# A change to a kernel

A Trainium2 kernel in raw Bass. Each change is traced through the code before it is run; then its result is given, and at the end why.

## The inputs

From the reference program:

~~~python
kernel_name = 'mk_perceiver_d2_seqx_r4_5500a8'
~~~

The reference program's inputs, by name, type and shape:

~~~text
x: float32 [8, 64, 256]
ctx_768: float32 [8, 1601, 192]
L0_xattn_Wq: float32 [256, 256]
L0_xattn_bq: float32 [256]
L0_xattn_Wk: float32 [192, 256]
L0_xattn_bk: float32 [256]
L0_xattn_Wv: float32 [192, 256]
L0_xattn_bv: float32 [256]
L0_xattn_Wo: float32 [256, 256]
L0_xattn_bo: float32 [256]
L0_xattn_ln_gamma: float32 [256]
L0_xattn_ln_beta: float32 [256]
L0_attn_gamma: float32 [256]
L0_attn_w_q: float32 [256, 1024]
L0_attn_w_kv: float32 [256, 2048]
L0_attn_null_kv: float32 [16, 4, 64]
L0_attn_q_scale: float32 [64]
L0_attn_k_scale: float32 [64]
L0_attn_w_out: float32 [1024, 256]
L0_ffn_ln_w: float32 [256]
L0_ffn_ln_b: float32 [256]
L0_ffn_router_w: float32 [256, 8]
L0_ffn_gate_w: float32 [8, 256, 512]
L0_ffn_up_w: float32 [8, 256, 512]
L0_ffn_down_w: float32 [8, 512, 256]
L0_ffn_sh_gate: float32 [256, 512]
L0_ffn_sh_up: float32 [256, 512]
L0_ffn_sh_down: float32 [512, 256]
L1_xattn_g_x: float32 [256]
L1_xattn_b_x: float32 [256]
L1_xattn_g_c: float32 [192]
L1_xattn_b_c: float32 [192]
L1_xattn_Wq: float32 [256, 1024]
L1_xattn_Wk: float32 [192, 1024]
L1_xattn_Wv: float32 [192, 1024]
L1_xattn_Wo: float32 [1024, 256]
L1_attn_Wq: float32 [256, 1024]
L1_attn_Wk: float32 [256, 1024]
L1_attn_Wv: float32 [256, 1024]
L1_attn_W_pre_th: float32 [16, 16]
L1_attn_W_post_th: float32 [16, 16]
L1_attn_mem_k: float32 [16, 4, 64]
L1_attn_mem_v: float32 [16, 4, 64]
L1_attn_head_scale_params: float32 [1, 16, 1, 1]
L1_attn_Wg: float32 [256, 1024]
L1_attn_bg: float32 [1024]
L1_attn_Wo: float32 [1024, 256]
L1_ffn_gate_w: float32 [8, 256]
L1_ffn_w1: float32 [8, 1024, 256]
L1_ffn_w2: float32 [8, 256, 1024]
~~~

## The kernel

This version passes the check below. Parts that the changes do not touch are left out, as marked.

~~~python
from contextlib import ExitStack
import concourse.bass as bass
from concourse import mybir
F32 = mybir.dt.float32
F16 = mybir.dt.float16
U32 = mybir.dt.uint32
ALU = mybir.AluOpType
ACT = mybir.ActivationFunctionType
AX = mybir.AxisListType
P = 128
B, N, D = 8, 64, 256
TOK = B * N
TT = TOK // P
DC = D // P
M, CD = 1601, 192
KT = -(-M // P)
MP = KT * P
# ... lines 18 to 20 left out
E = 8
# ... lines 22 to 25 left out
        self.sem, self.names, self.said = sem, names.split(), 0
# ... lines 27 to 30 left out
    def at(self, name, turn=0):
        return turn * len(self.names) + self.names.index(name) + 1
class Count:
    def __init__(self, sem, each, primed=0):
        self.sem, self.each, self.primed = sem, each, primed
    def at(self, turn, k):
        return turn * self.each + (k + 1 + self.primed)
def wait_apart(eng, sem, value, spare):
    eng.wait_ge(sem, value)
# ... lines 40 to 46 stand in the diff
    ins.then_inc(steps.done(f"{tag}_stats"), 1)
    dve.wait_ge(steps.sem, steps.at(f"{tag}_stats"))
# ... lines 49 to 54 stand in the diff
                                ALU.subtract, ALU.mult)
    ins.then_inc(steps.done(tag), 1)
    dve.wait_ge(steps.sem, steps.at(tag))
def layer_norm_root(pool, steps, roots, tag, work, minus_half):
    stats, aggr, rstd = work
    pool.wait_ge(steps.sem, steps.at(f"{tag}_aggr"))
    pool.tensor_scalar(rstd[:, :], aggr[:, :, 1], EPS, None, ALU.add).then_inc(roots.done(f"{tag}_var"), 1)
    pool.wait_ge(roots.sem, roots.at(f"{tag}_var"))
    pool.tensor_tensor(rstd[:, :], rstd[:, :], minus_half, ALU.pow).then_inc(roots.done(tag), 1)
# ... lines 64 to 66 left out
        sb = lambda name, shape, dt=F32: ctx.enter_context(nc.sbuf_tensor(name, shape, dt))
# ... lines 68 to 72 left out
        self.ident = sb("ident", [P, P])
# ... lines 74 to 76 left out
        self.norm_work = (sb("ln_stats", [P, TT, 6]), sb("ln_aggr", [P, TT, 2]), sb("ln_rstd", [P, TT]))
    def sem(self, name):
        self.sems.append(self.nc.alloc_semaphore(name=name))
        return self.sems[-1]
# ... lines 81 to 84 left out
def stage_load(core):
    nc, d = core.nc, core.dram
    loaded, made = core.sem("load_loaded"), core.sem("load_made")
    with nc.Block() as block:
        @block.sync
        def _(sp):
            sp.dma_start(core.x[:, :, :], d["x"].rearrange("(a b) n d -> (b n) a d", b=2)).then_inc(loaded, 16)
            sp.dma_start(core.ident[:, :], d["c_ident"]).then_inc(loaded, 16)
            sp.wait_ge(loaded, 32)
        @block.vector
        def _(dve):
            dve.memset(core.ones[:, :], 1.0)
            dve.memset(core.minus_half[:, :], -0.5)
            dve.wait_ge(loaded, 32)
            dve.tensor_copy(core.ident16[:, :], core.ident[:, :]).then_inc(made, 1)
def stage_store(core):
    nc, d = core.nc, core.dram
    stored = core.sem("stored")
    with nc.Block() as block:
        @block.sync
# ... lines 105 to 111 stand in the diff
        sb = lambda name, shape, dt=F32: ctx.enter_context(nc.sbuf_tensor(f"{tag}_{name}", shape, dt))
        g, b = sb("gamma", [P, DC]), sb("beta", [P, DC])
        psT = ctx.enter_context(nc.psum_tensor(f"{tag}_psT", [P, DC, TOK], F32))
        loaded = core.sem(f"{tag}_loaded")
        n_loads = DC * sum(v is not None for v in (gamma, beta))
        names = norm_steps("outer")
        if inner:
            names += " " + ("kept " if keep else "") + norm_steps("inner")
        vec = Steps(core.sem(f"{tag}_vector"), names)
        pe_s = Steps(core.sem(f"{tag}_tensor"), "transposed0 transposed1")
        roots = Steps(core.sem(f"{tag}_roots"), "outer_var outer" + (" inner_var inner" if inner else ""))
        last = vec.names[-1]
        done = core.sem(f"{tag}_evacuated")
        with nc.Block() as block:
            @block.sync
            def _(sp):
                for name, columns in ((gamma, g), (beta, b)):
                    for c in range(DC if name else 0):
                        sp.dma_start(columns[:, c:c + 1], d[name].rearrange("(c p o) -> c p o", p=P, o=1)[c])\
                            .then_inc(loaded, 16)
                prefetch(sp)
            @block.gpsimd
            def _(pool):
                for which in roots.names[1::2]:
                    layer_norm_root(pool, vec, roots, which, core.norm_work, core.minus_half[:, 0:TT])
                if pool_beside:
                    pool_beside(pool, lambda eng: eng.wait_ge(vec.sem, vec.at(last)))
            @block.vector
            def _(dve):
                layer_norm(dve, vec, roots, "outer", core.y, core.x, core.norm_work)
                if inner:
                    if keep:
# ... lines 144 to 150 stand in the diff
                        more = (b[:, c:c + 1], ALU.mult, ALU.add) if beta else (None, ALU.mult)
                        dve.tensor_scalar(core.yT[:, c, :], psT[:, c, :], g[:, c:c + 1], *more).then_inc(done, 1)
                else:
                    dve.wait_ge(pe_s.sem, pe_s.at("transposed0"))
                    dve.tensor_copy(core.yT[:, 0, :], psT[:, 0, :]).then_inc(done, 1)
            @block.scalar
            def _(act):
                if act_beside:
                    act_beside(act, lambda eng: eng.wait_ge(vec.sem, vec.at(last)))
                if not inner:
                    act.wait_ge(pe_s.sem, pe_s.at("transposed1"))
                    act.activation(core.yT[:, 1, :], psT[:, 1, :], ACT.Copy).then_inc(done, 1)
            @block.tensor
            def _(pe):
                pe.wait_ge(vec.sem, vec.at(last))
                for c in range(DC):
                    for t in range(TT):
                        ins = pe.transpose(psT[:, c, t * P:(t + 1) * P], core.y[:, t, c * P:(c + 1) * P],
                                           core.ident[:, :])
                    ins.then_inc(pe_s.done(f"transposed{c}"), 1)
def stage_l0_cross(core, norm):
    nc, d = core.nc, core.dram
    HD = D // H
# ... lines 174 to 178 left out
    halves = [slice(0, N), slice(N, P)]
    quarters = [slice(32 * k, 32 * k + 32) for k in range(HQ)]
    with ExitStack() as ctx:
        sb = lambda name, shape, dt=F32: ctx.enter_context(nc.sbuf_tensor(f"l0x_{name}", shape, dt))
        sem = lambda name: core.sem(f"l0x_{name}")
# ... lines 184 to 186 left out
        rows = sb("rows", [1, 2, D])
# ... lines 188 to 221 left out
        def load_chunk(sp, b, k):
            cols, src = of_chunk(k), d["c_ctxT"][b, :, :]
# ... lines 224 to 226 left out
        def prefetch(sp):
# ... lines 228 to 255 left out
        out_taken, moved, inverse, normed = sem("out_taken"), sem("moved"), sem("inverse"), sem("normed")
# ... lines 257 to 262 left out
        with ExitStack() as pctx, nc.Block() as block:
# ... lines 264 to 269 left out
            def _(sp):
# ... lines 271 to 282 left out
                for k, q in enumerate(quarters):
                    src = d["c_l0x_wo"].rearrange("(k t p) h n -> t h p k n", t=2, p=HD)[k // 2, k % 2]
# ... lines 285 to 294 left out
            def _(pool):
# ... lines 296 to 305 left out
                def root(g):
# ... lines 307 to 338 left out
            def _(pe):
# ... lines 340 to 363 left out
                def score(g):
# ... lines 365 to 377 left out
                def weigh(g):
# ... lines 379 to 558 left out
                    dve.wait_ge(ln_root.sem, ln_root.at("root", t))
# ... lines 560 to 575 left out
                dve.tensor_copy(biash[64:97, :], bias[64:97, :]).then_inc(setup.done("w_hi"), 1)
                take_query(0)
                sum_squares(0)
                dve.wait_ge(setup.sem, setup.at("w_hi"))
                dve.tensor_tensor(wAl[:, :], wA[:, :], wAh[:, :], ALU.subtract).then_inc(setup.done("w_lo"), 1)
# ... lines 581 to 649 left out
def stage_l0_self(core, norm):
    nc, d = core.nc, core.dram
    DH = 64
    NN = 2
    J = NN + N
    PR = H // 2
    W = H * DH
    halves = [slice(0, N), slice(N, P)]
    place = lambda h: h % 2 * PR + h // 2
    with ExitStack() as ctx:
        sb = lambda name, shape, dt=F32: ctx.enter_context(nc.sbuf_tensor(f"l0a_{name}", shape, dt))
        pb = lambda name, shape: ctx.enter_context(nc.psum_tensor(f"l0a_{name}", shape, F32))
        sem = lambda name: core.sem(f"l0a_{name}")
        w = sb("w", [P, DC, 3 * W])
        wo = sb("wo", [P, PR, D])
        scale = sb("scale", [P, 2])
# ... lines 666 to 677 left out
        qkT = sb("qkT", [P, 2, PR, P])
# ... lines 679 to 691 left out
        roots = Steps(sem("roots"), "norms")
# ... lines 693 to 700 left out
        def prefetch(sp):
# ... lines 702 to 719 left out
        with nc.Block() as block:
            @block.gpsimd
            def _(pool):
                pool.wait_ge(setup.sem, setup.at("guarded"))
                pool.tensor_tensor(nss[:, :], nss[:, :], core.minus_half[0:2 * H, 0:1], ALU.pow).then_inc(setup_root, 1)
                def root(j):
                    pool.wait_ge(vecA.sem, vecA.at("guarded", j))
                    pool.tensor_tensor(ss[:, :, :], ss[:, :, :],
                                       core.minus_half[:, 0:2 * H].rearrange("p (a h) -> p a h", a=2), ALU.pow)\
                        .then_inc(roots.done("norms"), 1)
                turns(pool, root, lambda i, more=False: root(i + 1), lambda i: None)
            @block.tensor
            def _(pe):
# ... lines 733 to 752 left out
                    pe.wait_ge(vecA.sem, vecA.at("normed", j))
# ... lines 754 to 760 left out
                def score(i):
# ... lines 762 to 780 left out
                def weigh(i):
                    pe.wait_ge(actB.sem, actB.at("eT", i))
                    pe.wait_ge(actA.sem, actA.at("v", i))
                    for bank in range(2):
                        pe.matmul(psS[:, bank, :], nT[:, :], nv[:, bank * 512:(bank + 1) * 512], start=True, stop=False,
                                  skip_group_check=True)
                        for h in range(8 * bank, 8 * bank + 8):
                            for half in halves:
                                ins = pe.matmul(psS[half, bank, (h % 8) * DH:(h % 8 + 1) * DH], eT[half, place(h), :],
                                                v[half, h * DH:(h + 1) * DH], start=False, stop=(h % 8 == 7),
                                                skip_group_check=True)
                    ins.then_inc(peB.done("out"), 1)
# ... lines 793 to 883 left out
                    dve.tensor_scalar(nk[:, :], nk[:, :], nss[:, 0:1], None, ALU.mult).then_inc(setup.done("normed"), 1)
                    dve.wait_ge(setup.sem, setup.at("normed"))
# ... lines 886 to 962 left out
def stage_experts(core, norm, tag, router, weights, chunks, gated, keep_top):
    nc, d = core.nc, core.dram
    FIRST = (2 if gated else 1) * DC * P
    WC = FIRST + D
    UN = 4
    SUB = chunks // UN
    SHARED = 1 if gated else 0
    ND = (TOK - 1) * keep_top // P
    NB = E + ND
# ... lines 972 to 978 stand in the diff
        sem = lambda name: core.sem(f"{tag}_{name}")
# ... lines 980 to 984 left out
        before = sb("before", [P, E + 1, E * 3])
# ... lines 986 to 999 left out
        share, score = sb("share", [P, 2, TT]), sb("score", [P, TT])
# ... lines 1001 to 1004 left out
            gate = sb("gate", [P, NB])
# ... lines 1006 to 1012 stand in the diff
        gh, gl = sb("gh", [P, 2, DC, P], F16), sb("gl", [P, 2, DC, P], F16)
        hh, hl = sb("hh", [P, 2, HW], F16), sb("hl", [P, 2, HW], F16)
        oh, ol = sb("oh", [P, 2, D], F16), sb("ol", [P, 2, D], F16)
        w32 = sb("w32", [P, RING, SUB * WC])
# ... lines 1017 to 1023 stand in the diff
            " hots diff" + places + " plus_one inverse share weights1 weights2 weights weights_hi weights_lo"
            " passed owner owner_u owner_hot"))
        pe_s = Steps(sem("route_tensor"), "logits ranks rows")
        act_s = Steps(sem("route_scalar"), "exp rows")
        x_hi, x_lo, y_scaled, y_hi, y_lo = sem("x_hi"), sem("x_lo"), sem("y_scaled"), sem("y_hi"), sem("y_lo")
        slotted, slot_added = sem("slotted"), sem("slot_added")
        tokened, token_added = sem("tokened"), sem("token_added")
        gathered, gather_hi, gather_lo = sem("gathered"), sem("gather_hi"), sem("gather_lo")
        gates_in, gated_in = sem("gates_in"), sem("gated_in")
# ... lines 1033 to 1042 stand in the diff
            sp.dma_start(w32[:, u % RING, :].rearrange("p (s n) -> p s n", n=WC),
                         d[weights][which, r * SUB:(r + 1) * SUB, :, :].rearrange("s p n -> p s n"))\
                .then_inc(w_loaded[u % RING], 16)
        def unit(u, shared_w, routed_w):
            e, r = u // UN, u % UN
            w, first = (shared_w, r * SUB) if e < SHARED else (routed_w, (e - SHARED) * chunks + r * SUB)
            return w[:, first:first + SUB, :].rearrange("p s n -> p (s n)")
# ... lines 1050 to 1065 stand in the diff
            if gated:
                sp.dma_start(gamma[:, :], d["L0_ffn_ln_w"].partition_broadcast(P)).then_inc(rows_loaded, 16)
                sp.dma_start(beta[:, :], d["L0_ffn_ln_b"].partition_broadcast(P)).then_inc(rows_loaded, 16)
            for u in range(RING):
                load_unit(sp, u)
        def pool_beside(pool, normed):
# ... lines 1072 to 1079 left out
            fill(before[:, :, :], [[1, E + 1], [-1, E], [0, 3]])
            fill(slots[:, :], [[1, NB * P]]).then_inc(made, 1)
# ... lines 1082 to 1101 stand in the diff
            psY = pctx.enter_context(nc.psum_tensor(f"{tag}_psY", [P, 512], F32))
            psA = pctx.enter_context(nc.psum_tensor(f"{tag}_psA", [P, TT, D], F32))
# ... lines 1104 to 1109 left out
            @block.sync
            def _(sp):
# ... lines 1112 to 1137 stand in the diff
                def clear(ps):
                    for bank in range(2):
# ... lines 1140 to 1161 left out
                def rows():
# ... lines 1163 to 1167 left out
                    ins.then_inc(pe_s.done("rows"), 1)
                def gather(j):
                    q, cols = j // 2, slice(j % 2 * P, j % 2 * P + P)
                    if j == 0:
                        pe.wait_ge(y_lo, 1)
                        if keep_top == 2:
                            pe.wait_ge(act_s.sem, act_s.at("rows"))
# ... lines 1175 to 1240 left out
                            pe.wait_ge(act_s.sem, act_s.at("rows"))
# ... lines 1242 to 1285 left out
            def _(act):
# ... lines 1287 to 1289 left out
                def hidden_hi(n):
                    if n >= 2:
                        act.wait_ge(down_done, n - 1)
                    if gated:
                        act.wait_ge(hidden, n + 1)
                        act.activation(hh[:, n % 2, :], hm[:, n % 2, :], ACT.Copy).then_inc(hid_hi, 1)
# ... lines 1296 to 1299 left out
                def take_gather_hi(j):
# ... lines 1301 to 1303 left out
                    act.activation(gh[:, j % 2, :, :].rearrange("p c s -> p (c s)"), psG, ACT.Copy).then_inc(gather_hi, 1)
                def take_out_hi(j):
# ... lines 1306 to 1312 left out
                    else:
                        act.activation(oh[:, j % 2, :], psY[:, 0:D], ACT.Copy).then_inc(out_hi, 1)
# ... lines 1315 to 1317 left out
                def take_rows():
                    act.wait_ge(pe_s.sem, pe_s.at("rows"))
                    for k in range(keep_top):
                        ins = act.activation(pos_row[:, k, :], psRow[k][:, :], ACT.Copy)
                    ins.then_inc(act_s.done("rows"), 1)
                if gated:
                    for c in range(DC):
                        act.activation(xh[:, c, :], core.yT[:, c, :], ACT.Copy).then_inc(x_hi, 1)
                else:
                    for u in range(EARLY_HI, RING):
                        split_hi(act, u)
                exp_share()
                if not gated:
                    take_rows()
                    take_gather_hi(0)
                for n in range(STEPS):
                    units = SPLIT_HI.get(n, [])
# ... lines 1335 to 1346 stand in the diff
                    for u in units[1:2]:
# ... lines 1348 to 1354 left out
            def _(dve):
                def hidden_units(n):
                    s = n % 2
                    if n >= 2:
                        dve.wait_ge(hid_lo, n - 1)
                    dve.wait_ge(silued, n + 1)
                    dve.tensor_tensor(hm[:, s, :], psH[:, s, 1, :], sg[:, s, :], ALU.mult).then_inc(hidden, 1)
                def hidden_lo(n):
                    s = n % 2
                    dve.wait_ge(hid_hi, n + 1)
                    if gated:
                        dve.wait_ge(hidden, n + 1)
                        dve.tensor_tensor(hl[:, s, :], hm[:, s, :], hh[:, s, :], ALU.subtract).then_inc(hid_lo, 1)
                    else:
                        ins = dve.scalar_tensor_tensor(hl[:, s, :], psH[:, s, :, :].rearrange("p i m -> p (i m)"), 0.0,
                                                       hh[:, s, :], ALU.max, ALU.subtract)
                        ins.then_inc(hid_lo, 1)
                def take_gather_lo(j):
                    dve.wait_ge(gather_hi, j + 1)
                    dve.tensor_tensor(gl[:, j % 2, :, :].rearrange("p c s -> p (c s)"), psG,
                                      gh[:, j % 2, :, :].rearrange("p c s -> p (c s)"), ALU.subtract).then_inc(gather_lo, 1)
                def take_out_lo(j):
# ... lines 1377 to 1381 left out
                    else:
                        dve.tensor_tensor(ol[:, j % 2, :], ps, oh[:, j % 2, :], ALU.subtract).then_inc(out_lo, 1)
                def gate_of(j):
# ... lines 1385 to 1387 left out
                    else:
                        dve.tensor_tensor(gates[:, :, :], psGate[:, j, :, :],
                                          owner_hot[:, j - E, None, :].to_broadcast([P, 2, E]), ALU.mult).then_inc(gates_in, 1)
# ... lines 1391 to 1409 left out
                        dve.wait_ge(act_s.sem, act_s.at("rows"))
# ... lines 1411 to 1420 left out
                def choose():
# ... lines 1422 to 1445 left out
                def weigh():
# ... lines 1447 to 1465 left out
                def find_places():
                    dve.wait_ge(pe_s.sem, pe_s.at("ranks"))
                    dve.tensor_tensor(over[:, :, :], psCount[:, :, None].to_broadcast([P, E, 3]),
                                      full[:, None, :].to_broadcast([P, E, 3]), ALU.is_gt).then_inc(vec.done("over"), 1)
# ... lines 1470 to 1494 left out
                def find_owners():
                    dve.tensor_tensor(passed[:, :, :], extra[:, None, 1:E + 1].to_broadcast([P, ND, E]), nth[:, :, :], ALU.is_le)\
# ... lines 1497 to 1501 left out
                    if keep_top == 2:
                        dve.tensor_tensor(owner_hot[:, :, :], iota[:, None, :].to_broadcast([P, ND, E]),
# ... lines 1504 to 1532 stand in the diff
                    j = n - NSH
                    if not (gated and n == 0):
                        if gated:
                            hidden_units(n)
                        split_some(units[0:2])
# ... lines 1538 to 1543 stand in the diff
                        if keep_top == 2:
                            gate_of(j + 1)
                    split_some(units[2:])
# ... lines 1547 to 1556 left out
def stage_l1_self(core, norm):
    nc, d = core.nc, core.dram
    DH, NM = 64, 4
    J = NM + N
    DROPPED = J - 64
    PR = H // 2
    W = H * DH
    U = P // 8
    UH = U // 2
    QK_SCALE = 10.0
    halves = [slice(0, N), slice(N, P)]
    with ExitStack() as ctx:
        sb = lambda name, shape, dt=F32: ctx.enter_context(nc.sbuf_tensor(f"l1a_{name}", shape, dt))
        pb = lambda name, shape: ctx.enter_context(nc.psum_tensor(f"l1a_{name}", shape, F32))
        sem = lambda name: core.sem(f"l1a_{name}")
# ... lines 1572 to 1575 left out
        wpre, wpost = sb("wpre", [P, P]), sb("wpost", [P, P])
# ... lines 1577 to 1585 left out
        qkT = sb("qkT", [P, 2, PR, P])
        sT, sTm = sb("sT", [P, N, H]), sb("sTm", [P, P, H])
# ... lines 1588 to 1602 left out
        roots = Steps(sem("roots"), "norms")
# ... lines 1604 to 1611 left out
        def prefetch(sp):
# ... lines 1613 to 1630 left out
        psA, psB = pb("psA", [P, 4, 512]), pb("psB", [P, 4, 512])
        psA_blocks = psA[:, :, :].rearrange("p a (b q) -> p (a b) q", q=P)
        psB_blocks = psB[:, :, :].rearrange("p a (b q) -> p (a b) q", q=P)
        quarter = lambda k: slice(32 * k, 32 * k + NM)
        with nc.Block() as block:
            @block.gpsimd
            def _(pool):
                pool.wait_ge(setup.sem, setup.at("guarded"))
                pool.tensor_tensor(mss[:, :], mss[:, :], core.minus_half[0:H * NM, 0:1], ALU.pow).then_inc(setup_root, 1)
                def root(j):
                    pool.wait_ge(vecA.sem, vecA.at("guarded", j))
                    pool.tensor_tensor(ss[:, :, :], ss[:, :, :],
                                       core.minus_half[:, 0:2 * H].rearrange("p (a h) -> p a h", a=2), ALU.pow)\
                        .then_inc(roots.done("norms"), 1)
                turns(pool, root, lambda i, more=False: root(i + 1), lambda i: None)
            @block.tensor
            def _(pe):
# ... lines 1648 to 1661 left out
                def transpose_qk(j):
                    pe.wait_ge(actA.sem, actA.at("v", j))
                    pe.wait_ge(vecA.sem, vecA.at("normed", j))
                    for a in range(2):
                        for pr in range(PR):
                            ins = pe.transpose(psA_blocks[:, a * PR + pr, :],
                                               qk[:, a, 2 * pr:2 * pr + 2, :].rearrange("p h k -> p (h k)"),
                                               core.ident[:, :])
                    ins.then_inc(peA.done("qkT"), 1)
                def project_vg(j):
                    pe.wait_ge(actA.sem, actA.at("qk", j))
                    project(range(4, 8)).then_inc(peA.done("vg"), 1)
                def score(i):
# ... lines 1675 to 1696 stand in the diff
                                        memrows[:, :], start=True, stop=True)
                    ins.then_inc(peB.done("r"), 1)
                def mix(i):
                    pe.wait_ge(vecB.sem, vecB.at("r", i))
                    pe.wait_ge(actB.sem, actB.at("rm", i))
                    for a in range(4):
                        ins = pe.matmul(psB[:, a, 0:U // 4 * J], wpre[:, :],
                                        r[:, a * 4:(a + 1) * 4, :].rearrange("p u j -> p (u j)"), start=True, stop=True)
# ... lines 1705 to 1714 stand in the diff
                    pe.wait_ge(vecA.sem, vecA.at("v", i))
                    pe.wait_ge(actB.sem, actB.at("aTm", i))
                    for h in range(H):
                        pe.matmul(psB[:, 2 + h // 8, h % 8 * DH:(h % 8 + 1) * DH], aTm[:, h, :], mv[:, h, :],
                                  start=(h % 8 == 0), stop=False, skip_group_check=True)
                    for h in range(H):
                        for half in halves:
                            ins = pe.matmul(psB[half, 2 + h // 8, h % 8 * DH:(h % 8 + 1) * DH], aT[half, h, :],
                                            v[half, h * DH:(h + 1) * DH], start=False, stop=(h % 8 == 7),
                                            skip_group_check=True)
                    ins.then_inc(peB.done("out"), 1)
# ... lines 1726 to 1736 left out
                def first(j):
# ... lines 1738 to 1740 left out
                    pe.transpose(psB[:, 0, 0:H * NM], mk[:, :], core.ident[0:H * NM, 0:H * NM]).then_inc(setup_T, 1)
# ... lines 1742 to 1767 left out
            def _(act):
# ... lines 1769 to 1775 left out
                    act.wait_ge(peA.sem, peA.at("qkT", j))
# ... lines 1777 to 1786 left out
                    act.wait_ge(peB.sem, peB.at("sT", i))
# ... lines 1788 to 1793 left out
                def take_rm(i):
                    act.wait_ge(peB.sem, peB.at("r", i))
                    act.activation(r[:, :, 0:NM], psB[:, 2, 0:U * NM].rearrange("p (u m) -> p u m", m=NM), ACT.Copy,
                                   scale=QK_SCALE).then_inc(actB.done("rm"), 1)
# ... lines 1798 to 1873 left out
                    dve.wait_ge(peB.sem, peB.at("sT", i))
# ... lines 1875 to 1968 left out
def stage_l1_cross(core, norm):
    nc, d = core.nc, core.dram
    DH = 64
    W = H * DH
    PR = H // 2
# ... lines 1974 to 1977 left out
    halves = [slice(0, N), slice(N, P)]
# ... lines 1979 to 1985 left out
    with ExitStack() as ctx:
        sb = lambda name, shape, dt=F32, to=ctx: to.enter_context(nc.sbuf_tensor(f"l1x_{name}", shape, dt))
        sem = lambda name: core.sem(f"l1x_{name}")
# ... lines 1989 to 1999 left out
        def load_context(sp, j, part):
            tiles = slice(0, SPLIT) if part == 0 else slice(SPLIT, KT)
            src = d["c_ctx"][j, :, :] if isinstance(j, int) else d["c_ctx"][bass.ds(j, 1), :, :].rearrange("a n k -> (a n) k")
# ... lines 2003 to 2016 left out
        def root(pool, m, j):
# ... lines 2018 to 2023 left out
        with ExitStack() as inner:
# ... lines 2025 to 2027 left out
            def prefetch(sp):
# ... lines 2029 to 2040 left out
            with nc.Block() as block:
                @block.gpsimd
                def _(pool):
                    for m in range(KT):
                        root(pool, m, 0)
                @block.tensor
                def _(pe):
# ... lines 2048 to 2053 left out
                    for h in range(H):
                        pr = h // 2
# ... lines 2056 to 2065 left out
                def _(act):
                    for pr in range(PR):
                        act.wait_ge(q_done, pr + 1)
                        for odd, r in enumerate(halves):
                            ins = act.activation(qT[r, pr, odd, :], psQ[r, pr, :], ACT.Copy)
                        ins.then_inc(q_taken, 1)
                    for h in range(H):
                        cols = slice(h * N, (h + 1) * N)
                        act.wait_ge(folded, h + 1)
                        if h == 0:
                            act.wait_ge(gscaled, 1)
                        for ab, q in enumerate((qAh, qSB)):
                            ins = act.activation(q[:, 0:B, cols], psF[:, h % 4, ab, :].rearrange("p (b q) -> p b q", q=N),
                                                 ACT.Copy, scale=gscale[:, ab:ab + 1])
                        ins.then_inc(q_hi, 1)
# ... lines 2081 to 2117 left out
        for main in (False, True):
            name = "loop" if main else "first"
            with ExitStack() as pctx, nc.Block() as block:
# ... lines 2121 to 2127 left out
                          m_names(main), banks[1])
                def turns(eng, body):
# ... lines 2130 to 2139 stand in the diff
                        sp.wait_ge(c_lo.sem, c_lo.at(0, SPLIT - 1))
                        load_context(sp, 1, 0)
# ... lines 2142 to 2148 stand in the diff
                        load_context(sp, b + 2, 1)
                @block.gpsimd
                def _(pool):
                    def body(b, j, slot, turn):
                        for n in range(KT):
                            for m in tiles(n):
                                root(pool, m, j)
                    if main:
                        turns(pool, body)
                @block.tensor
                def _(pe):
# ... lines 2160 to 2183 left out
                    def spread_shift(j, turn):
                        pe.wait_ge(shifted.sem, shifted.at(j, 0))
                        for c, bank in enumerate((bM, bT)):
                            ps = bank.bank(f"sh{c}")
                            pe.wait_ge(bank.taken, bank.free(f"sh{c}", turn))
# ... lines 2189 to 2192 left out
                    def score(n, c, b, s):
# ... lines 2194 to 2204 left out
                    def weigh(n, c, b, s):
                        keys, e = (P if n < KT - 1 else TAIL), (s + n) % 2
                        pe.wait_ge(e_split.sem, e_split.at(b, 2 * n + c))
                        if n == 0 and c == 0:
                            pe.wait_ge(out_taken.sem, out_taken.at(b, -1))
                        for g in range(4 * c, 4 * c + 4):
                            cols, o = slice(g * P, (g + 1) * P), g // 2 * 512 + g % 2 * VW
                            first = n == 0 and g % 2 == 0
                            pe.matmul(psO[:, o:o + VW], eh[0:keys, e, cols], ch[0:keys, s, n, 0:VW],
                                      start=first, stop=False, skip_group_check=True)
                            pe.matmul(psO[:, o + 1:o + VW], eh[0:keys, e, cols], cl[0:keys, s, n, :],
                                      start=False, stop=False, skip_group_check=True)
                            ins = pe.matmul(psO[:, o:o + VW], el[0:keys, e, cols], ch[0:keys, s, n, 0:VW],
                                            start=False, stop=(n == KT - 1), skip_group_check=True)
                        if c == 1:
                            ins.then_inc(weighed.sem, 1)
                    def body(b, j, slot, turn):
                        s = 1 - slot
                        for n in range(KT if main else KT + 2):
                            ms, ts = m_jobs(n, main), t_jobs(n, main)
                            work = []
                            if main:
                                work = [(score, n, 0), (score, n, 1)] + ([(weigh, n - 1, 0), (weigh, n - 1, 1)] if n else [])
# ... lines 2228 to 2244 left out
                def _(act):
# ... lines 2246 to 2258 left out
                    def body(b, j, slot, turn):
# ... lines 2260 to 2281 left out
                def _(dve):
# ... lines 2283 to 2299 left out
                    def body(b, j, slot, turn):
# ... lines 2301 to 2358 left out
        with ExitStack() as pctx, nc.Block() as block:
# ... lines 2360 to 2363 left out
            def _(sp):
                sp.dma_start(wvA[:, :], d["L1_xattn_Wv"][0:P, :]).then_inc(wv_loaded, 16)
                for half in halves:
                    sp.dma_start(wvB[half, :], d["L1_xattn_Wv"][P:CD, :]).then_inc(wv_loaded, 16)
                sp.dma_start(wo[:, :, :], d["L1_xattn_Wo"].rearrange("(c p) n -> p c n", p=P)).then_inc(wo_loaded, 16)
# ... lines 2369 to 2371 left out
            def _(pe):
# ... lines 2373 to 2380 left out
                def values(g):
# ... lines 2382 to 2388 left out
                    rows = halves[g % 2]
# ... lines 2390 to 2417 left out
            def take_job(eng, k):
                kind, g = JOBS[k]
                eng.wait_ge(turned, k + 1)
                dst, c = (aTA[:, g % 2], 0) if kind == "A" else (aTB[:, g // 2 % 2], 1)
# ... lines 2422 to 2425 left out
            def _(act):
                def take(k):
                    dst, src, c = take_job(act, k)
                    for hh in range(2):
                        ins = act.activation(dst[:, hh, :, :], src[:, hh, :, :], ACT.Identity,
                                             scale=gcol[:, c:c + 1], bias=bcol[:, c:c + 1])
# ... lines 2432 to 2465 left out
def norm(core, tag, inner=None):
    return lambda prefetch, **beside: stage_norm(core, tag, inner, prefetch, **beside)
# ... lines 2468 to 2478 left out
        core = Core(nc, ctx, dram)
# ... lines 2480 to 2491 left out
    rows, cols = np.arange(N)[:, None], np.arange(N + 2)[None, :]
# ... lines 2493 to 2510 left out
    rows = np.zeros((B + 1, MP, CD), np.float32)
# ... lines 2512 to 2523 left out
        e, _, f = w.shape
        return w.reshape(e, DC, P, f // P, P).transpose(0, 3, 2, 1, 4).reshape(e, f // P, P, DC * P)
    def last(w):
        e, f, _ = w.shape
# ... lines 2528 to 2562 left out
~~~

## The check

Each version is built for the chip and then run in the instruction-level simulator with its race detector on. The run must end, and the outputs must be finite and agree with the reference within bounds. A version can fail by a data race, a semaphore race, a deadlock, NaN or inf, wrong values, a read of memory that it has not written, or a refusal by the build. The simulator fills memory that was never written with NaN and refuses most reads of bytes that still belong to an earlier tile.

## Change 1, to the kernel above

~~~diff
--- before.py
+++ after.py
@@ -40,7 +40,7 @@
     eng.sem_inc(spare, 1)
 def norm_steps(tag):
     return f"{tag}_stats {tag}_aggr {tag}"
-def layer_norm(dve, steps, roots, tag, dst, src, work):
+def layer_norm(dve, steps, roots, tag, dst, src, work, beside=None):
     stats, aggr, rstd = work
     for t in range(TT):
         ins = dve.bn_stats(stats[:, t, :], src[:, t, :])
@@ -49,6 +49,8 @@
     for t in range(TT):
         ins = dve.bn_aggr(aggr[:, t, :], stats[:, t, :])
     ins.then_inc(steps.done(f"{tag}_aggr"), 1)
+    if beside:
+        beside(dve, "root")
     dve.wait_ge(roots.sem, roots.at(tag))
     for t in range(TT):
         ins = dve.tensor_scalar(dst[:, t, :], src[:, t, :], aggr[:, t, 0:1], rstd[:, t:t + 1],
@@ -105,7 +107,7 @@
         def _(sp):
             sp.dma_start(d["out"].rearrange("(a b) n d -> (b n) a d", b=2), core.x[:, :, :]).then_inc(stored, 16)
             sp.wait_ge(stored, 16)
-def stage_norm(core, tag, inner, prefetch, pool_beside=None, act_beside=None):
+def stage_norm(core, tag, inner, prefetch, pool_beside=None, act_beside=None, dve_beside=None):
     nc, d = core.nc, core.dram
     gamma, beta, keep = inner or (None, None, False)
     with ExitStack() as ctx:
@@ -144,7 +146,10 @@
                         dve.tensor_tensor(core.x[:, :, :], core.x[:, :, :], core.y[:, :, :], ALU.add)\
                            .then_inc(vec.done("kept"), 1)
                         dve.wait_ge(vec.sem, vec.at("kept"))
-                    layer_norm(dve, vec, roots, "inner", core.y, core.y, core.norm_work)
+                    layer_norm(dve, vec, roots, "inner", core.y, core.y, core.norm_work, dve_beside)
+                if dve_beside:
+                    dve_beside(dve, "transposes")
+                if inner:
                     dve.wait_ge(loaded, 16 * n_loads)
                     for c in range(DC):
                         dve.wait_ge(pe_s.sem, pe_s.at(f"transposed{c}"))
@@ -972,7 +977,7 @@
     STEPS = SHARED * chunks + NB
     NSH = SHARED * chunks
     UNITS = (E + SHARED) * UN
-    RING = 14 if gated else 6
+    RING = 13 if gated else 6
     HW = 512 if gated else 1024
     with ExitStack() as ctx:
         sb = lambda name, shape, dt=F32: ctx.enter_context(nc.sbuf_tensor(f"{tag}_{name}", shape, dt))
@@ -1006,7 +1011,7 @@
         yh, yl = sb("yh", [P, TT, D], F16), sb("yl", [P, TT, D], F16)
         if gated:
             xh, xl = sb("xh", [P, DC, TOK], F16), sb("xl", [P, DC, TOK], F16)
-            gamma, beta = sb("gamma_rows", [P, D]), sb("beta_rows", [P, D])
+            gamma, beta, y2 = sb("gamma_rows", [P, D]), sb("beta_rows", [P, D]), sb("y2", [P, TT, D])
             sg, hm = sb("sg", [P, 2, HW]), sb("hm", [P, 2, HW])
             sh, sl = sb("sh", [P, chunks, WC], F16), sb("sl", [P, chunks, WC], F16)
         to_slots, to_tokens = sb("to_slots", [P, 2, TT, 2 * P], F16), sb("to_tokens", [P, 2, TOK], F16)
@@ -1017,7 +1022,7 @@
         wh, wl = sb("wh", [P, E * chunks, WC], F16), sb("wl", [P, E * chunks, WC], F16)
         loaded, rows_loaded, made, zeroed = sem("loaded"), sem("rows_loaded"), sem("made"), sem("zeroed")
         w_loaded = [sem(f"w_loaded{r}") for r in range(RING)]
-        w_hi, w_lo_vector, w_lo_pool = sem("w_hi"), sem("w_lo_vector"), sem("w_lo_pool")
+        w_hi, w_lo = sem("w_hi"), sem("w_lo")
         places = " over over_before extra step_up place_up place place_sum chosen pos pos16"
         vec = Steps(sem("route_vector"), "logits best index indexf hot" + (
             " diff plus_one inverse" + places + " passed owner owner_u" if gated else
@@ -1033,10 +1038,8 @@
         up_done, silued, hidden, hid_hi, hid_lo, down_done = [sem(n) for n in
                                                                ("up_done", "silued", "hidden", "hid_hi", "hid_lo", "down_done")]
         out_hi, out_lo, combined, summed = sem("out_hi"), sem("out_lo"), sem("combined"), sem("summed")
-        by_pool = lambda u: u < SHARED * UN or u % 2 == 1
-        nth_lo = lambda u: sum(by_pool(v) == by_pool(u) for v in range(u + 1))
         def lo_done(eng, u):
-            eng.wait_ge(w_lo_pool if by_pool(u) else w_lo_vector, nth_lo(u))
+            eng.wait_ge(w_lo, u + 1)
         def load_unit(sp, u):
             e, r = u // UN, u % UN
             which = e - SHARED if e >= SHARED else E
@@ -1050,16 +1053,16 @@
         def split_hi(act, u):
             act.wait_ge(w_loaded[u % RING], u // RING * 16 + 16)
             act.activation(unit(u, sh if gated else None, wh), w32[:, u % RING, :], ACT.Copy).then_inc(w_hi, 1)
-        def split_lo(eng, u):
-            eng.wait_ge(w_hi, u + 1)
-            eng.tensor_tensor(unit(u, sl if gated else None, wl), w32[:, u % RING, :], unit(u, sh if gated else None, wh),
-                              ALU.subtract).then_inc(w_lo_pool if by_pool(u) else w_lo_vector, 1)
+        def split_lo(dve, u):
+            dve.wait_ge(w_hi, u + 1)
+            dve.tensor_tensor(unit(u, sl if gated else None, wl), w32[:, u % RING, :], unit(u, sh if gated else None, wh),
+                              ALU.subtract).then_inc(w_lo, 1)
         if gated:
-            EARLY_HI, EARLY_LO = 2 * UN, UN
-            SPLIT_HI = {n: list(range((n + 2) * UN, (n + 3) * UN)) for n in range(E - 1)}
-            SPLIT_LO = {n: list(range(n * UN, (n + 1) * UN)) for n in range(1, E + 1)}
+            EARLY_HI = 2 * UN
+            SPLIT_HI = {n: list(range(n * UN, (n + 1) * UN)) for n in range(2, E + 1)}
+            SPLIT_LO = {1: [3, 4], 2: [5, 6], 3: [7]} | {n: list(range(4 * n - 8, 4 * n - 4)) for n in range(4, 11)}
         else:
-            EARLY_HI, EARLY_LO = 2, 2
+            EARLY_HI = 2
             SPLIT_HI = SPLIT_LO = {n: list(range(5 * n + 6, min(5 * n + 11, UNITS))) for n in range(6)}
         def prefetch(sp):
             sp.dma_start(rw[:, :, :], d[router].rearrange("(c p) e -> p c e", p=P)).then_inc(loaded, 16)
@@ -1082,20 +1085,22 @@
             pool.wait_ge(made, 1)
             pool.tensor_scalar(before[:, :, :], before[:, :, :], 0.0, None, ALU.is_gt)
             pool.tensor_scalar(earlier[:, :], slots[:, 0:P], slot_of[:, 0:1], None, ALU.is_gt).then_inc(made, 1)
-            for u in range(EARLY_LO):
-                if by_pool(u):
-                    split_lo(pool, u)
-            if not gated:
-                normed(pool)
-                pool.wait_ge(y_hi, 1)
-                pool.tensor_tensor(yl[:, :, :], core.y[:, :, :], yh[:, :, :], ALU.subtract).then_inc(y_lo, 1)
         def act_beside(act, normed):
             for u in range(EARLY_HI):
                 split_hi(act, u)
             if not gated:
                 normed(act)
                 act.activation(yh[:, :, :], core.y[:, :, :], ACT.Copy).then_inc(y_hi, 1)
-        norm(prefetch, pool_beside=pool_beside, act_beside=act_beside)
+        def dve_beside(dve, where):
+            if where == "root":
+                split_lo(dve, 0)
+            elif gated:
+                dve.wait_ge(rows_loaded, 32)
+                dve.tensor_tensor(y2[:, :, :], core.y[:, :, :], gamma[:, None, :].to_broadcast([P, TT, D]), ALU.mult)\
+                   .then_inc(y_scaled, 1)
+            else:
+                split_lo(dve, 0)
+        norm(prefetch, pool_beside=pool_beside, act_beside=act_beside, dve_beside=dve_beside)
         with ExitStack() as pctx, nc.Block() as block:
             psH = pctx.enter_context(nc.psum_tensor(f"{tag}_psH", [P, 2, 2, 512], F32))
             psX = pctx.enter_context(nc.psum_tensor(f"{tag}_psX", [P, 512], F32))
@@ -1112,26 +1117,6 @@
                 for u in range(RING, UNITS):
                     lo_done(sp, u - RING)
                     load_unit(sp, u)
-            @block.gpsimd
-            def _(pool):
-                if gated:
-                    pool.wait_ge(rows_loaded, 32)
-                    pool.tensor_tensor(core.y[:, :, :], core.y[:, :, :], gamma[:, None, :].to_broadcast([P, TT, D]),
-                                       ALU.mult).then_inc(y_scaled, 1)
-                    pool.wait_ge(y_scaled, 1)
-                    pool.tensor_tensor(core.y[:, :, :], core.y[:, :, :], beta[:, None, :].to_broadcast([P, TT, D]),
-                                       ALU.add).then_inc(y_scaled, 1)
-                    pool.wait_ge(vec.sem, vec.at("inverse"))
-                    pool.wait_ge(y_scaled, 2)
-                    for t in range(TT):
-                        ins = pool.tensor_scalar(core.y[:, t, :], core.y[:, t, :], score[:, t:t + 1], None, ALU.mult)
-                    ins.then_inc(y_scaled, 1)
-                    split_lo(pool, EARLY_LO + 1)
-                    pool.wait_ge(y_hi, 1)
-                    pool.tensor_tensor(yl[:, :, :], core.y[:, :, :], yh[:, :, :], ALU.subtract).then_inc(y_lo, 1)
-                for u in range(EARLY_LO + (2 if gated else 0), UNITS):
-                    if by_pool(u):
-                        split_lo(pool, u)
             @block.tensor
             def _(pe):
                 owners = {}
@@ -1335,12 +1320,16 @@
                     j = n - NSH
                     if gated:
                         activate(n)
+                    if gated and n == 0:
+                        act.wait_ge(vec.sem, vec.at("inverse"))
+                        act.wait_ge(y_scaled, 2)
+                        for t in range(TT):
+                            ins = act.activation(yh[:, t, :], y2[:, t, :], ACT.Copy, scale=score[:, t:t + 1])
+                        ins.then_inc(y_hi, 1)
                     for u in units[0:1]:
                         split_hi(act, u)
                     hidden_hi(n)
                     if gated and n == 1:
-                        act.wait_ge(y_scaled, 3)
-                        act.activation(yh[:, :, :], core.y[:, :, :], ACT.Copy).then_inc(y_hi, 1)
                         take_rows()
                     if 0 <= j + 1 < NB:
                         take_gather_hi(j + 1)
@@ -1504,29 +1493,44 @@
                                           owner[:, :, None].to_broadcast([P, ND, E]), ALU.is_equal).then_inc(vec.done("owner_hot"), 1)
                 def split_some(units):
                     for u in units:
-                        if not by_pool(u):
-                            split_lo(dve, u)
+                        split_lo(dve, u)
+                def tokens_lo():
+                    dve.wait_ge(y_hi, 1)
+                    if gated:
+                        for t in range(TT):
+                            ins = dve.scalar_tensor_tensor(yl[:, t, :], y2[:, t, :], score[:, t:t + 1], yh[:, t, :],
+                                                           ALU.mult, ALU.subtract)
+                        ins.then_inc(y_lo, 1)
+                    else:
+                        dve.tensor_tensor(yl[:, :, :], core.y[:, :, :], yh[:, :, :], ALU.subtract).then_inc(y_lo, 1)
                 dve.memset(zeros[:, :], 0.0)
                 dve.memset(ones16[:, :], 1.0).then_inc(zeroed, 1)
                 if gated:
                     for c in range(DC):
                         dve.wait_ge(x_hi, c + 1)
                         dve.tensor_tensor(xl[:, c, :], core.yT[:, c, :], xh[:, c, :], ALU.subtract).then_inc(x_lo, 1)
+                    choose()
+                    split_some([1])
+                    weigh()
+                    dve.wait_ge(y_scaled, 1)
+                    dve.tensor_tensor(y2[:, :, :], y2[:, :, :], beta[:, None, :].to_broadcast([P, TT, D]), ALU.add)\
+                       .then_inc(y_scaled, 1)
+                    hidden_units(0)
+                    find_places()
+                    hidden_lo(0)
+                    split_some([2])
+                    tokens_lo()
                 else:
-                    split_some(range(EARLY_LO))
-                choose()
-                if gated:
-                    weigh()
-                    hidden_units(0)
-                    hidden_lo(0)
-                find_places()
-                if not gated:
+                    tokens_lo()
+                    choose()
+                    split_some([1])
+                    find_places()
                     slot_matrix(0)
                     weigh()
-                    split_some(range(EARLY_LO, UN))
+                    split_some([2, 3])
                     take_gather_lo(0)
                     gate_of(0)
-                    split_some(range(UN, RING))
+                    split_some([4, 5])
                     find_owners()
                 for n in range(STEPS):
                     units = SPLIT_LO.get(n, [])
@@ -1538,6 +1542,7 @@
                         hidden_lo(n)
                     if gated and n == 1:
                         slot_matrix(0)
+                    if gated and n == 4:
                         find_owners()
                     if 0 <= j + 1 < NB:
                         take_gather_lo(j + 1)
@@ -1675,22 +1680,24 @@
                     pe.wait_ge(setup.sem, setup.at("mkT"))
                     wait_apart(pe, actA.sem, actA.at("qkT", i), core.spare)
                     for pr in range(PR):
+                        for half in halves:
+                            for odd, rows in enumerate(halves):
+                                pe.matmul(psB[half, odd, pr * N:(pr + 1) * N], qkT[rows, 1, pr, half],
+                                          qkT[rows, 0, pr, half], start=True, stop=True)
+                    for pr in range(PR):
                         for odd, rows in enumerate(halves):
                             h = 2 * pr + odd
-                            for half in halves:
-                                pe.matmul(psB[half, odd, pr * N:(pr + 1) * N], qkT[rows, 1, pr, half],
-                                          qkT[rows, 0, pr, half], start=True, stop=True)
                             ins = pe.matmul(psB[quarter(h // 4), 2 + odd, pr % 2 * P:(pr % 2 + 1) * P],
                                             mkT[rows, h * NM:(h + 1) * NM], qkT[rows, 0, pr, :], start=True, stop=True)
                     ins.then_inc(peB.done("sT"), 1)
                 def to_rows(i):
                     pe.wait_ge(vecB.sem, vecB.at("sT", i))
                     pe.wait_ge(actB.sem, actB.at("sTm", i))
-                    for u in range(U):
-                        half, at = halves[u // UH], u % UH
-                        pe.matmul(psB[:, u // UH, at * N:(at + 1) * N],
-                                  sT[half, at * 8:(at + 1) * 8, :].rearrange("j q h -> j (q h)"),
-                                  core.ident[half, half], start=True, stop=True)
+                    for at in range(UH):
+                        for k, half in enumerate(halves):
+                            pe.matmul(psB[:, k, at * N:(at + 1) * N],
+                                      sT[half, at * 8:(at + 1) * 8, :].rearrange("j q h -> j (q h)"),
+                                      core.ident[half, half], start=True, stop=True)
                     for u in range(U):
                         ins = pe.matmul(psB[:, 2, u * NM:(u + 1) * NM],
                                         sTm[:, u * 8:(u + 1) * 8, :].rearrange("j q h -> j (q h)"),
@@ -1705,10 +1712,13 @@
                     ins.then_inc(peB.done("mixed"), 1)
                 def mix_back(i):
                     pe.wait_ge(vecB.sem, vecB.at("e", i))
-                    for u in range(U):
-                        pe.matmul(psB_blocks[halves[u // UH], u % UH, :], e[:, u, NM:J], wpost[:, :], start=True, stop=True)
-                        ins = pe.matmul(psB[quarter(u // 4), 2, u % 4 * P:(u % 4 + 1) * P], e[:, u, 0:NM], wpost[:, :],
-                                        start=True, stop=True)
+                    for at in range(UH):
+                        for k, half in enumerate(halves):
+                            pe.matmul(psB_blocks[half, at, :], e[:, k * UH + at, NM:J], wpost[:, :], start=True, stop=True)
+                    for at in range(U // 4):
+                        for k in range(4):
+                            ins = pe.matmul(psB[quarter(k), 2, at * P:(at + 1) * P], e[:, k * U // 4 + at, 0:NM],
+                                            wpost[:, :], start=True, stop=True)
                     ins.then_inc(peB.done("aT"), 1)
                 def weigh(i):
                     pe.wait_ge(vecB.sem, vecB.at("aT", i))
@@ -2130,10 +2140,8 @@
                     if not main:
                         body(None, 0, 0, 0)
                         return
-                    with eng.Fori(0, B // 2) as i:
-                        for s in range(2):
-                            b = i * 2 + s
-                            body(b, i * 2 + (s + 1), 1 - s, b)
+                    for b in range(B):
+                        body(b, b + 1, (b + 1) % 2, b)
                 @block.sync
                 def _(sp):
                     if not main:
@@ -2142,7 +2150,7 @@
                         sp.wait_ge(c_lo.sem, c_lo.at(0, KT - 1))
                         load_context(sp, 1, 1)
                         return
-                    with sp.Fori(0, B - 1) as b:
+                    for b in range(B - 1):
                         sp.wait_ge(c_lo.sem, c_lo.at(b, KT + SPLIT - 1))
                         load_context(sp, b + 2, 0)
                         sp.wait_ge(c_lo.sem, c_lo.at(b, KT + KT - 1))
~~~

### Trace

1. Hunks in order.
 - `layer_norm`/`stage_norm`: a DVE callback at "root" (inner norm only) and at "transposes".
 - `stage_experts`: `RING` 14 to 13 when gated; new SBUF tile `y2`.
 - `w_lo` replaces the two split semaphores; all `split_lo` work goes to DVE.
 - `SPLIT_HI`/`SPLIT_LO` tables change; the Pool block is removed.
 - `yh` is made by ACT at n == 0 from `y2` and `score`; `yl` by DVE `tokens_lo`.
 - DVE order changes; `find_owners` moves to n == 4.
 - `stage_l1_self`: matmul order in `score`, `to_rows`, `mix_back`, banks 0 to 3 of `psB`.
 - `stage_l1_cross`: hardware loops become Python loops.

2. Does the single `w_lo` count match unit order? `lo_done` waits `w_lo >= u + 1`, so DVE must split 0, 1, 2, ... in order. Gated: 0 at "root", `split_some([1])` after `choose()`, `split_some([2])`, then n=1: 3,4; n=2: 5,6; n=3: 7; n=4: `range(8, 12)`; n=10: `range(32, 36)`. UNITS = 9*4 = 36, so the last is 35. Within a step `units[0:2]` precedes `units[2:]`. Non-gated: 0 at "transposes", 1, then 2,3, then 4,5, then n=0: 6..10, n=5: 31 of 32. One writer, an unbroken sequence.

3. Does `w_hi` agree? Gated `EARLY_HI = 8` gives 0..7; n=2 gives 8..11; n=8 gives 32..35. Each `split_lo` waits `w_hi >= u + 1`, and ACT is the only writer. ACT's n=2 comes before DVE's n=4. Closed.

4. Is "root" called exactly once for the gated stage? `layer_norm(... "inner", ..., dve_beside)` is the only place passing it, so it needs `inner`. The gated stage applies `L0_ffn_ln_w` itself to `core.y`, which fits an inner norm whose gamma and beta go to `yT`. The non-gated callback splits unit 0 in its `else`, and splits it once only if `inner` is absent. The registration lines are left out; the callback's shape agrees with both.

5. Can DVE block at "root"? `split_lo(0)` waits `w_hi >= 1`; `act_beside` runs first on ACT and waits only for `w_loaded`, filled by `prefetch(sp)`. SP's gamma/beta loads before it wait for nothing. ACT does not wait for DVE until after its splits. No cycle.

6. Ring of 13: unit u goes to slot u % 13 after `lo_done(sp, u - RING)`; the wait in `split_hi` is `u // RING * 16 + 16`. Unit 13 waits for lo(0). Units 20..23 (ACT n=5) wait for lo(7..10); lo(10) is in DVE's n=4 tail, before any DVE need of ACT's n=5. Units 32..35 (ACT n=8) wait for lo(19..22), lo(22) at DVE n=7. DVE runs one step ahead of the need. The overwrite of `w32` is ordered after both readers, since lo follows hi.

7. Does DVE deliver in time for PE? Shared step n uses unit n (chunks 4 by the 512-wide HW, SUB 1). Unit 3 is split at n=1, before step 3. Expert 0 uses 4..7, finished at n=3 right after `hidden_units(3)`, which needs only the up product of step 3. Expert 7, step 11, has 32..35 at n=10. Each split precedes the DVE waits on the step that uses it. Non-gated: expert n+1 needs up to unit 4n+7, and step n first splits 5n+6 and 5n+7. Ring 6 there: ACT n=0 loads up to unit 10 need lo(4), split before the loop. Closed.

8. `y2` ordering. First write: DVE multiply at "transposes", after `dve.wait_ge(steps.sem, steps.at(tag))` in `layer_norm`, so `core.y` is complete; `rows_loaded >= 32` covers `gamma` and `beta`. PE's transposes only read `core.y`. Second write waits `y_scaled >= 1`. ACT waits `y_scaled >= 2` and `vec.at("inverse")`, the wait under which the Pool block used `score`. DVE's `tokens_lo` waits `y_hi`, which carries both facts, as well as `yh`.

9. Are the operands legal? `activation(... ACT.Copy, scale=score[:, t:t + 1])` takes a per-partition scale, which the Trainium skill's ScalarE page allows. `scalar_tensor_tensor` computes y2*score - yh, SBUF inputs from partition 0, so no different-quadrant pair. Value: yh rounds the same product to half precision, yl holds the rest. `core.y` left unscaled has no printed later reader in the stage.

10. Cycle at the start of the gated block? DVE: `choose`, 1, `weigh`, beta add, `hidden_units(0)` (needs `silued` 1). ACT: `activate(0)`, then waits for inverse and `y_scaled` 2, both before `hidden_units(0)` in DVE order, then `hidden_hi(0)`. DVE then `find_places` (needs PE ranks), `hidden_lo(0)`, `tokens_lo`. The open question is PE: a down product of step 0 placed before ranks would now hang, because `hidden_lo(0)` follows `find_places`. The PE body is left out. ACT's `take_rows` stays at n == 1, after `hidden_hi(1)`; nothing printed puts ranks behind down(0). Likewise a PE wait on "owner_u" before step 4 would hang; `owners = {}` hints at a look-up when extra blocks (j >= 8, n >= 12) come. Neither becomes a finding.

11. `vec` order: the gated names run inverse, places, then passed and owner. The new calls `choose`, `weigh`, `find_places`, and `find_owners` at n == 4 keep it. Non-gated: choose, find_places, weigh, find_owners, unchanged.

12. Removed Pool waits: the norm-block `normed(pool)` guarded only the deleted `yl`. Non-gated `tokens_lo` reads `core.y` after the earlier block and waits `y_hi`.

13. Space: 13*3072 + 4096 against 14*3072 is +1024 bytes per partition. The total cannot be formed, because many tiles are left out.

14. L1 self. `score`: rows 0-63 write bank 0 and rows 64-127 bank 1; the memory keys write banks 2 and 3 by the same `odd`. The skill's PSUM page forbids different row tiles in one bank at once; alternating row tiles here go to different banks. `to_rows`: row half k writes bank k, u = k*8 + at, the same cells as before. `mix_back`: contraction over all partitions; halves are column tiles, disjoint partitions, which that page permits. e index k*16//4 + at = 4k + at matches quarter(k), column at. Each matmul is start and stop alone, so cleared bits cost nothing. `ins` is the last one issued, and matmuls complete in order.

15. L1 cross: b = 0, 3, 7 give slots 1, 0, 0; the old `1 - s` gives the same. j runs to 8; `load_context(sp, b + 2, ...)` reaches 8, and the context has B + 1 = 9 rows. Its source has an integer branch. `out_taken.at(0, -1)` is an ordinary small integer. The dynamic order of waits and increments is unchanged.

16. Weighing: no printed fault. The riskiest new access is ACT's read of `y2` and `score` at n == 0, closed by `act.wait_ge(y_scaled, 2)` with the wait on "inverse". The remaining doubt is the unseen PE order and the SBUF total. The forecast is a pass.

Verdict before the run: it passes the check (chance of passing: 82 in 100).

### Result

The version passed the check. It also gave the right result on a Trainium2 chip.

## Why change 1 passed

A near version deadlocked:

~~~text
DeadlockException: Deadlock detected!
simulate(): machine quiescent with 13 timeline(s) still parked — deadlock:
  Core 0: DVE waits for ACT, ACT waits for SP, SP waits for DVE.
  The program has branches, so an instruction said to be still to come may never run.
  Core 0: DVE is stuck at I-11991 (TensorTensor, kernel.py:1350): l0f_silued (Sem138) is 4 and must be >= 5. ACT I-11753 (Activation, kernel.py:1274) would add 1, but comes 3 instructions after I-11747, where ACT is stuck; 10 more instructions would add to it.
  Core 0: ACT is stuck at I-11747 (Activation, kernel.py:1055): l0f_w_loaded8 (Sem113) is 16 and must be >= 32. SP I-9950 (DMACopy, 
~~~

From that version to this one:

~~~diff
--- before.py
+++ after.py
@@ -1060,5 +1060,5 @@
         if gated:
             EARLY_HI = 2 * UN
-            SPLIT_HI = {n: list(range((n + 2) * UN, (n + 3) * UN)) for n in range(E - 1)}
+            SPLIT_HI = {n: list(range(n * UN, (n + 1) * UN)) for n in range(2, E + 1)}
             SPLIT_LO = {1: [3, 4], 2: [5, 6], 3: [7]} | {n: list(range(4 * n - 8, 4 * n - 4)) for n in range(4, 11)}
         else:
~~~

The place most likely to break is the `w32` ring, now 13 slots, with DVE doing every `split_lo`. `load_unit` for unit u waits `lo_done(sp, u - RING)`; `split_hi` waits for that load; DVE's next `hidden_units` waits for ACT.

In the near version ACT step n splits units 4n+8 to 4n+11, so step 3 takes 20 to 23. Unit 21 is slot 8 and needs `w_loaded8` at 21 // 13 * 16 + 16 = 32. SP may load it only after lo(8). DVE reaches lo(8) in step 4, after `hidden_units(4)`, which waits `silued` >= 5. ACT gives that in step 4, behind its stuck split. These are the message's three waits: `silued` 4 of 5, `l0f_w_loaded8` 16 of 32, and SP on DVE. Unit 20 needs lo(7), split in DVE step 3, so 21 is the first to stick.

The passing line `range(n * UN, (n + 1) * UN)` puts 20 to 23 in ACT step 5. ACT step n then needs at most lo(4n-10), which DVE has split by the end of step n-1 (in step n-1 itself from n=5 on), needing nothing of ACT's step n in the printed lines.

The rule, from code and message: on in-order queues, a slot's release must not sit behind work that waits for its refill.

The trace in hindsight. Step 6 decided it: units 20 to 23 at ACT n=5 need lo(7..10), with lo(10) at DVE n=4; units 32 to 35 need lo(19..22), with lo(22) at n=7. These recount correctly.



Steps 7 and 13 take `chunks` as 4 and SUB as 1; neither is printed. Step 4 rests on the unseen norm registrations, step 10 on the unseen PE body and the left-out `weigh` body, step 15 on mostly unseen bodies. Step 16 ranked the `y2` read as riskiest, while the near version broke at the ring that step 6 closed.

The pass settles step 10's doubts about ranks and "owner_u", and the space doubt of step 13, for the tested build.

To carry over. When a ring shrinks or its splits move between engines, compute for each refill which release it needs, and check that the releasing engine reaches that release without waiting for work queued behind the refill's consumer.
